# A change to a kernel

A Trainium2 kernel in raw Bass. Each change is traced through the code before it is run; then its result is given, and at the end why.

## The kernel

This version passes the check below. Lines that stand in the diff are not repeated here, as marked.

~~~python
import concourse.bass as bass
from concourse import mybir
from contextlib import ExitStack
def stencil_adapter_kernel(nc, x, dt_b, expert_id, A_grid, B_grid, down_W, down_b, up_W, up_b,
                           expert_W, expert_b, domain_emb, ln_gamma, ln_beta, out):
    fp32, i32 = mybir.dt.float32, mybir.dt.int32
    ALU, ACT, AX = mybir.AluOpType, mybir.ActivationFunctionType, mybir.AxisListType
    NB, S, DD = x.shape
    A, E = down_b.shape[0], expert_b.shape[0]
    P = 128
# ... lines 11 to 16 stand in the diff
    V_UPB, V_DOWNB = ROWS, ROWS + CB
    GRAD = (3.0, -3.0, 1.0, 0.0)
    GRAD2 = (4.0, -6.0, 4.0, -1.0)
    EDGE = (-3.0, 4.0, -1.0)
    x_v = x.rearrange("b (p t) d -> b p (t d)", t=T)
    out_v = out.rearrange("b (p t) d -> b p (t d)", t=T)
    grid_v = [g.rearrange("c (p t) d -> c p t d", t=T) for g in (A_grid, B_grid)]
    comb_dram = nc.dram_tensor("comb_dram", [ROWS, P, DD + CB], fp32, kind="Internal").ap()
    ctx = ExitStack()
    with ctx:
        def sb(name, shape, dt=fp32):
            return ctx.enter_context(nc.sbuf_tensor(name, shape, dt))
        def pb(name, shape):
            return ctx.enter_context(nc.psum_tensor(name, shape, fp32))
        def sem(name):
            return ctx.enter_context(nc.semaphore(name))
        c_xp, c_xm, c_yp, c_ym, c_c, c_z = (sb(n, [P, T, DD]) for n in ("c_xp", "c_xm", "c_yp", "c_ym", "c_c", "c_z"))
        c_yghost = sb("c_yghost", [P, 2, T, 4])
# ... lines 35 to 41 stand in the diff
        vecT = sb("vecT", [P, P])
# ... lines 43 to 48 stand in the diff
        U, V, Yp, Ym, C = (sb(n, [P, 2, T, H]) for n in ("U", "V", "Yp", "Ym", "C"))
        Z = sb("Z", [P, T, DD])
        D = sb("D", [P, T, H])
        yg_part = sb("yg_part", [P, 2, T, 4])
        de_part = sb("de_part", [P, 2, T, 3])
        xT = sb("xT", [P, CB, S])
        xbT = sb("xbT", [P, CB, S])
        hT = sb("hT", [A, S])
        comb = sb("comb", [P, 2, DD + CB])
        total = sb("total", [P, 4, 2])
        neg_mean = sb("neg_mean", [P, 4, 2])
        squares = sb("squares", [P, 4, 2])
        spent = sb("spent", [P, 2, DD])
        var = sb("var", [P, 4, 2])
# ... lines 63 to 73 stand in the diff
        upN = U[:, 1, :, :].rearrange("p t h -> p (t h)")[:, 0:DD]
        vec_a = V[:, 0, 0, 0:P]
        vec_b = V[:, 1, 0, 0:P]
        expert = sb("expert", [A, 2, A])
# ... lines 78 to 91 stand in the diff
        comb_stored = [sem(f"comb_stored{k}") for k in range(2)]
        stored = [sem(f"stored{n}") for n in range(4)]
# ... lines 94 to 101 stand in the diff
            with eng.Fori(LEAD // 2, NB // 2 - 1) as i:
                body(i * 2, 0)
                body(i * 2 + 1, 1)
            body(NB - 2, 0), body(NB - 1, 1)
        def pair_of(b, k, h, back):
            q = b * 2 + (h - back)
            return (q, (2 * k + h - back) % 4) if known(q, 0) else None
# ... lines 109 to 127 stand in the diff
                sp.dma_start(expert[:, k, :], expert_W[i * 2 + k]).then_inc(expert_in[k], 16)
            def comb_stores(i, k):
                sp.wait_ge(s["comb_sb_ready"], i * 2 + (k + 1))
                sp.dma_start(comb_dram[i * 2 + k], comb[:, k, :]).then_inc(comb_stored[k], 16)
            for k in range(2):
                expert_loads(0, k)
            with sp.Fori(1, E // 2) as i:
                for k in range(2):
                    expert_loads(i, k)
                    comb_stores(i - 1, k)
            for k in range(2):
                comb_stores(E // 2 - 1, k)
            for k in range(2):
                comb_stores(E // 2, k)
# ... lines 142 to 151 stand in the diff
                src = g[:, n, :, :].rearrange("p a d -> p (a d)")
                sp.dma_start(out_v[bass.ds(b2, 1), :, th * 2 * DD:(th + 1) * 2 * DD].rearrange("a p d -> p (a d)"),
                             src).then_inc(stored[n], 16)
# ... lines 155 to 166 stand in the diff
                            sp.wait_ge(s["out_ready"], (b - back) * 2 + (th + 1))
                            store_pair((b - back, th), (2 * (k - back) + th) % 4)
            all_batches(sp, body)
            for q in range(2 * NB - 5, 2 * NB):
                sp.wait_ge(s["out_ready"], q + 1)
                store_pair((q // 2, q % 2), q % 4)
            for n in range(4):
                sp.wait_ge(stored[n], 16 * (NB // 2))
        @block.gpsimd
        def _(pool):
            pool.memset(wide[:, :], 0.0).then_inc(s["seeded"], 1)
            for tile, value in ((minus_half, -0.5), (one_over_d, 1.0 / DD), (eps, EPS)):
                pool.memset(tile[:, :], value).then_inc(s["seeded"], 1)
# ... lines 180 to 201 stand in the diff
                pool.wait_ge(s["var_done"], q + 1)
                pool.tensor_tensor(out=var_eps[:, n, :], in0=var[:, n, :], in1=eps[:, :], op=ALU.add).then_inc(s["ve_done"], 1)
                pool.wait_ge(s["ve_done"], q + 1)
                pool.tensor_tensor(out=rstd[:, n, :], in0=var_eps[:, n, :], in1=minus_half[:, :], op=ALU.pow).then_inc(s["rstd_ready"], 1)
            def body(b, k):
                for h in range(2):
                    products(b, k, h)
            all_batches(pool, body)
            for q in range(2 * NB - 5, 2 * NB):
                inverse_deviation(q, q % 4)
        @block.scalar
# ... lines 213 to 219 stand in the diff
            act.wait_ge(s["zeroed"], 3)
            act.dma_start(vec_a[0:E, :], expert_b).then_inc(s["vecs_in"], 16)
            act.dma_start(vec_b[0:E, :], domain_emb).then_inc(s["vecs_in"], 16)
            act.dma_start(vec_b[KEEP0:KEEP0 + 1, :], domain_emb[0:1, :]).then_inc(s["vecs_in"], 16)
# ... lines 224 to 253 stand in the diff
                act.activation(comb[:, k, DD:DD + CB], biasT[:, :, bass.ds(i * 2 + k, 1)].rearrange("p c a -> p (c a)"), ACT.Copy)
                act.activation(comb[:, k, 0:DD], src, ACT.Copy).then_inc(s["comb_sb_ready"], 1)
            def comb_row(i, k):
                act.wait_ge(s["comb_ps_ready"], i * 2 + (k + 1))
                comb_out(i, k, y_ps[2 + k][:, :])
            for k in range(2):
                comb_row(0, k)
            with act.Fori(1, E // 2) as i:
                for k in range(2):
                    comb_row(i, k)
            for k in range(2):
                comb_out(E // 2, k, upT[:, :])
            def statistics(q, n):
                if known(q):
                    act.wait_ge(s["squares_done"], q * 2)
                for j in range(2):
                    act.wait_ge(s["y_ready"], q * 2 + (j + 1))
                    act.activation(spent[:, j, :], y_ps[2 * (n % 2) + j][:, :], ACT.Identity,
                                   accum_out=total[:, n, j:j + 1]).then_inc(s["total_done"], 1)
                act.wait_ge(s["total_done"], q * 2 + 2)
                act.activation(neg_mean[:, n, :], total[:, n, :], ACT.Copy, scale=-1.0 / DD).then_inc(s["mean_done"], 1)
                act.wait_ge(s["mean_done"], q + 1)
                for j in range(2):
                    act.activation(spent[:, j, :], y_ps[2 * (n % 2) + j][:, :], ACT.Square, bias=neg_mean[:, n, j:j + 1],
# ... lines 278 to 283 stand in the diff
                    act.wait_ge(s["h_ready"], b + 0)
                    act.wait_ge(s["xb_ready"], b * CB)
                for c in range(CB):
# ... lines 287 to 295 stand in the diff
                act.wait_ge(s["x_taken"], b * CB + CB)
# ... lines 297 to 308 stand in the diff
            pe.wait_ge(s["wide_ready"], 1)
            pe.wait_ge(s["down_in"], 16)
            for c in range(CB):
                last = pe.transpose(x_ps[0][:, c * P:c * P + P], downN[:, c * P:c * P + P], ident)
            last.then_inc(s["weights_t"], 1)
            pe.wait_ge(s["up_in"], 16)
            for c in range(CB):
# ... lines 316 to 322 stand in the diff
                last = pe.matmul(y_ps[0][:, c * P:c * P + ROWS], upT[:, c * P:c * P + P], vecT[:, 0:ROWS], start=True, stop=True)
            last.then_inc(s["bias_ps"], 1)
            def comb_row(i, k):
                pe.wait_ge(expert_in[k], i * 16 + 16)
                if known(i):
                    pe.wait_ge(s["comb_sb_ready"], i * 2 + (k - 1))
                pe.matmul(y_ps[2 + k][:, :], expert[:, k, :], upT[:, :], start=True, stop=True).then_inc(s["comb_ps_ready"], 1)
            for k in range(2):
                comb_row(0, k)
            with pe.Fori(1, E // 2) as i:
                for k in range(2):
                    comb_row(i, k)
            def stencil(b, k, h):
                if h == 0:
                    pe.wait_ge(f_in[k], batch_loads(b, k))
# ... lines 338 to 346 stand in the diff
                    for t in range(T):
                        add(f[:, k, t, cols], t, start=(t == 0))
                    for t in range(T):
                        add(C[:, h, t, loc], t)
                    for t in range(T):
                        add(Yp[:, h, t, loc], t)
                    for t in range(T):
                        add(Ym[:, h, t, loc], t)
                    for t in range(T):
                        add(U[:, h, t, loc], (t - 1) % T, shift_up if t == 0 else None)
                    for t in range(T):
# ... lines 358 to 364 stand in the diff
                for t in (2 * th, 2 * th + 1):
                    if t == 0:
                        pe.wait_ge(s["hid_ready"], b + 1)
                        pe.wait_ge(comb_in[k], batch_combs(b, k))
                        pe.wait_ge(s["xb_ready"], b * CB + CB)
                    if known(b):
                        pe.wait_ge(s["g_done"], (b - 1) * T + (t + 1))
                    pe.matmul(y_ps[t][:, :], hT[:, t * P:t * P + P], comb[:, k, 0:DD], start=True, stop=False, skip_group_check=True)
                    for c in range(CB):
# ... lines 374 to 392 stand in the diff
        @block.vector
        def _(dve):
            dve.memset(vec_a, 0.0).then_inc(s["zeroed"], 1)
# ... lines 396 to 407 stand in the diff
            dve.wait_ge(s["idx_step"], 3)
            dve.tensor_tensor(out=idx_w[:, 3, :], in0=idx_w[:, 0, :], in1=idx_w[:, 1, :], op=ALU.add).then_inc(s["idx_step"], 1)
            dve.wait_ge(s["idx_step"], 4)
# ... lines 411 to 417 stand in the diff
                    r = j if side == 0 else 3 - j
                    col = j if side == 0 else DD - 4 + j
                    sign = 1.0 if side == 0 else -1.0
                    w = c_yghost[:, side, :, j]
                    dve.tensor_scalar(w, c_yp[:, :, col], 0.5 * GRAD2[r], None, ALU.mult).then_inc(s["edge_ready"], 1)
                    n_edge += 1
                    if GRAD[r]:
                        dve.wait_ge(s["edge_ready"], n_edge)
# ... lines 426 to 463 stand in the diff
                                                  op0=ALU.mult, op1=ALU.mult))
                    step(dve.scalar_tensor_tensor(out=rb0[:, r, :], in0=rb0[:, r, :], scalar=w_grad2[:, r:r + 1], in1=rf[:, r, :],
# ... lines 466 to 478 stand in the diff
                    step(dve.tensor_scalar(e, z[:, col:col + 1], -sign * EDGE[0], None, ALU.mult))
                    settle()
                    for jj, wgt in ((j1, EDGE[1]), (j2, EDGE[2])):
# ... lines 482 to 488 stand in the diff
                dve.wait_ge(s["u_ready"], b + 1)
                if known(b):
                    dve.wait_ge(s["x_ready"], (b - 1) * CB + (2 * h + 2))
                z0, z1 = (0, H + 1) if h == 0 else (H + 1, DD)
                dve.tensor_tensor(out=Z[:, :, z0:z1], in0=u[:, k, :, z0:z1], in1=c_z[:, :, z0:z1], op=ALU.mult).then_inc(s["z_done"], 1)
# ... lines 494 to 500 stand in the diff
                else:
                    dve.tensor_tensor(out=D[:, :, 0:H - 1], in0=Z[:, :, H + 1:DD], in1=Z[:, :, H - 1:DD - 2], op=ALU.subtract).then_inc(s["d_done"], 1)
                dve.wait_ge(s["edge_parts"], n + 1)
# ... lines 504 to 515 stand in the diff
                for j in range(2):
                    dve.wait_ge(s["squares_done"], q * 2 + (j + 1))
                    dve.scalar_tensor_tensor(out=g[:, n, j, :], in0=y_ps[2 * (n % 2) + j][:, :], scalar=neg_mean[:, n, j:j + 1],
                                             in1=gamma[:, :], op0=ALU.add, op1=ALU.mult).then_inc(s["g_done"], 1)
            def finish(q, n):
                dve.wait_ge(s["rstd_ready"], q + 1)
                dve.wait_ge(s["g_done"], q * 2 + 2)
                for j in range(2):
                    last = dve.scalar_tensor_tensor(out=g[:, n, j, :], in0=g[:, n, j, :], scalar=rstd[:, n, j:j + 1], in1=beta[:, :],
                                                    op0=ALU.mult, op1=ALU.add)
                last.then_inc(s["out_ready"], 1)
            def norm_slot(b, k, h):
                for back, what in ((4, centre), (5, finish)):
                    q = pair_of(b, k, h, back)
                    if q:
                        what(*q)
            def body(b, k):
                for h in range(2):
                    row_terms(b, k, h)
                    if isinstance(b, int) and (b, h) == (0, 0):
                        row_ghosts()
                    norm_slot(b, k, h)
            dve.wait_ge(s["weights_t"], 2)
            all_batches(dve, body)
            for m in range(5):
                q = 2 * NB - 4 + m
                if q < 2 * NB:
                    centre(q, q % 4)
                finish(q - 1, (q - 1) % 4)
_INS = ['x', 'condB_dt', 'itok_B_0_15', 'L0_cond_A_grid', 'L0_cond_B_grid', 'L1_cond_down_W', 'L1_cond_down_b',
        'L1_cond_up_W', 'L1_cond_up_b', 'L1_cond_expert_W', 'L1_cond_expert_b', 'L1_cond_domain_emb',
        'L1_cond_ln_gamma', 'L1_cond_ln_beta']
def kernel(**inputs):
    import numpy as _np
    import concourse.bacc as _bacc
    from concourse import mybir as _mybir
    from concourse.bass_utils import run_bass_kernel_spmd as _run
    nc = _bacc.Bacc("TRN2", target_bir_lowering=False, num_devices=1)
    arrays, args = {}, []
    for name in _INS:
        a = _np.ascontiguousarray(inputs[name])
        arrays[f"in_{name}_dram"] = a
        args.append(nc.dram_tensor(f"in_{name}_dram", a.shape, _mybir.dt.from_np(a.dtype), kind="ExternalInput").ap())
    args.append(nc.dram_tensor("out_0_dram", inputs["x"].shape, _mybir.dt.float32, kind="ExternalOutput").ap())
    stencil_adapter_kernel(nc, *args)
    r = _run(nc, [arrays], core_ids=[0])
    return r.results[0]["out_0_dram"]
~~~

## The check

Each version is built for the chip and then run in the instruction-level simulator with its race detector on. The run must end, and the outputs must be finite and agree with the reference within bounds. A version can fail by a data race, a semaphore race, a deadlock, NaN or inf, wrong values, a read of memory that it has not written, or a refusal by the build. The simulator fills memory that was never written with NaN and refuses most reads of bytes that still belong to an earlier tile.

## Change 1, to the kernel above

~~~diff
--- before.py
+++ after.py
@@ -11,6 +11,7 @@
     T = S // P
     CB = DD // P
     H = DD // 2
+    EDGE_OPS = 20
     LEAD = 4
     EPS = 1e-5
     KEEP0, KEEPN, ROWS = E, E + 1, E + 2
@@ -35,7 +36,7 @@
         c_dedge = sb("c_dedge", [P, 2, T, 3])
         wide = sb("wide", [P, P + 4])
         ident, shift_up, shift_down = wide[:, 2:P + 2], wide[:, 3:P + 3], wide[:, 1:P + 1]
-        dts = sb("dts", [P, NB])
+        dts = sb("dts", [P, 2])
         gamma, beta = sb("gamma", [P, DD]), sb("beta", [P, DD])
         downT = sb("downT", [P, CB, A])
         upT = sb("upT", [A, DD])
@@ -43,6 +44,7 @@
         biasT = sb("biasT", [P, CB, ROWS])
         rows = sb("rows", [1, NB], i32)
         ghosts = sb("ghosts", [P, DD])
+        picks = sb("picks", [P, 2 * NB])
         minus_half, one_over_d, eps = (sb(n, [P, 2]) for n in ("minus_half", "one_over_d", "eps"))
         f = sb("f", [P, 2, T, DD])
         u = sb("u", [P, 2, T, DD])
@@ -63,11 +65,10 @@
         var_eps = sb("var_eps", [P, 4, 2])
         rstd = sb("rstd", [P, 4, 2])
         g = sb("g", [P, 4, 2, DD])
-        rf = sb("rf", [2 * NB, T, DD])
-        rb2 = sb("rb2", [2 * NB, T, DD])
-        ra0, rb0 = xT[0:2 * NB, :, :], xbT[0:2 * NB, :, :]
-        w_grad, w_grad2, w_z = (sb(n, [2 * NB, 4]) for n in ("w_grad", "w_grad2", "w_z"))
-        dt2 = sb("dt2", [2 * NB, 1])
+        rf, rb2 = (sb(n, [P, 2, DD]) for n in ("rf", "rb2"))
+        ra0, rb0 = xT[:, 0:2, :], xbT[:, 0:2, :]
+        w_grad, w_grad2, w_z = (sb(n, [P, 2]) for n in ("w_grad", "w_grad2", "w_z"))
+        dt2 = sb("dt2", [P, 1])
         halfX, halfY = g[:, 0:2, :, :], g[:, 2:4, :, :]
         flat = lambda v: v.rearrange("p a b d -> p (a b d)")
         downN = U[:, 0, :, :].rearrange("p t h -> p (t h)")[:, 0:DD]
@@ -78,14 +79,15 @@
         idx_i = sb("idx_i", [1, NB], i32)
         idx_w = sb("idx_w", [1, 4, NB])
         x_ps = [pb(f"x_ps{n}", [P, S]) for n in range(2)]
-        h_ps = pb("h_ps", [A, S])
+        u_ps = pb("u_ps", [P, T, H])
         y_ps = [pb(f"y_ps{n}", [P, DD]) for n in range(T)]
-        names = ("grid_in small_in border_in vecs_in zeroed seeded wide_ready down_in up_in "
-                 "half_ready coef_ready edge_ready weights_t weights_ready vec_sum vec_t vec_ready bias_ps bias_ready "
+        names = ("small_in border_in vecs_in zeroed seeded wide_ready down_in up_in "
+                 "half_ready sum_ready c_ready z_ready coef_ready edge_ready weights_t weights_ready vec_sum vec_t vec_ready bias_ps bias_ready "
                  "comb_ps_ready comb_sb_ready border_step ghosts_ready idx_step rows_ready "
-                 "u_ready z_done d_done xp_done edge_parts edges_done xm_done uv_done y_done "
+                 "picks_ready u_ready u_ps_ready z_done d_done xp_done edge_parts edges_done xm_done uv_done y_done "
                  "x_ready x_taken xb_ready h_ready hid_ready y_ready total_done mean_done squares_done g_done var_done ve_done rstd_ready out_ready")
         s = {n: sem(n) for n in names.split()}
+        grid_in = {n: sem(f"grid_in_{n}") for n in ("A0", "B0", "A1", "B1", "B2")}
         f_in = [sem(f"f_in{k}") for k in range(2)]
         comb_in = [sem(f"comb_in{k}") for k in range(2)]
         expert_in = [sem(f"expert_in{k}") for k in range(2)]
@@ -94,8 +96,9 @@
         def known(n, least=1):
             return not isinstance(n, int) or n >= least
         def batch_loads(b, k):
+            return (b - k) * 16 + 32
+        def batch_combs(b, k):
             return (b - k) * 8 + 16
-        batch_combs = batch_loads
         def all_batches(eng, body):
             for b in range(LEAD):
                 body(b, b % 2)
@@ -109,19 +112,24 @@
         block = ctx.enter_context(nc.Block())
         @block.sync
         def _(sp):
-            sp.dma_start(c_ym[:, :, :], grid_v[0][1]).then_inc(s["grid_in"], 16)
-            sp.dma_start(c_yp[:, :, :], grid_v[1][1]).then_inc(s["grid_in"], 16)
-            sp.dma_start(c_xp[:, :, :], grid_v[1][0]).then_inc(s["grid_in"], 16)
-            sp.dma_start(c_xm[:, :, :], grid_v[0][0]).then_inc(s["grid_in"], 16)
-            sp.dma_start(c_z[:, :, :], grid_v[1][2]).then_inc(s["grid_in"], 16)
+            sp.dma_start(c_xp[:, :, :], grid_v[1][0]).then_inc(grid_in["B0"], 16)
+            sp.dma_start(c_xm[:, :, :], grid_v[0][0]).then_inc(grid_in["A0"], 16)
+            sp.dma_start(c_yp[:, :, :], grid_v[1][1]).then_inc(grid_in["B1"], 16)
+            sp.dma_start(c_ym[:, :, :], grid_v[0][1]).then_inc(grid_in["A1"], 16)
             sp.dma_start(f[:, 0, :, :], x_v[0]).then_inc(f_in[0], 16)
+            sp.dma_start(dts[:, 0:1], dt_b[0:1].partition_broadcast(P)).then_inc(f_in[0], 16)
+            sp.dma_start(c_z[:, :, :], grid_v[1][2]).then_inc(grid_in["B2"], 16)
+            for m in range(2):
+                for side in range(2):
+                    r0 = 2 * m + (0, S - 4)[side]
+                    p0 = 2 * NB * m + NB * side
+                    p1 = p0 + NB
+                    sp.dma_start(rf[p0:p1, :, :], x[:, r0:r0 + 2, :]).then_inc(s["border_in"], 16)
+                    sp.dma_start(dt2[p0:p1, :], dt_b.rearrange("(b a) -> b a", a=1)).then_inc(s["border_in"], 16)
+                    for dst, src in ((ra0[p0:p1], A_grid[0]), (rb0[p0:p1], B_grid[0]), (rb2[p0:p1, :, :], B_grid[2])):
+                        sp.dma_start(dst, src[r0:r0 + 2, :].partition_broadcast(NB)).then_inc(s["border_in"], 16)
             sp.dma_start(f[:, 1, :, :], x_v[1]).then_inc(f_in[1], 16)
-            for side, r0 in ((0, 0), (1, S - 4)):
-                p0, p1 = side * NB, (side + 1) * NB
-                sp.dma_start(rf[p0:p1, :, :], x[:, r0:r0 + 4, :]).then_inc(s["border_in"], 16)
-                sp.dma_start(dt2[p0:p1, :], dt_b.rearrange("(b a) -> b a", a=1)).then_inc(s["border_in"], 16)
-                for dst, src in ((ra0[p0:p1], A_grid[0]), (rb0[p0:p1], B_grid[0]), (rb2[p0:p1, :, :], B_grid[2])):
-                    sp.dma_start(dst, src[r0:r0 + 4, :].partition_broadcast(NB)).then_inc(s["border_in"], 16)
+            sp.dma_start(dts[:, 1:2], dt_b[1:2].partition_broadcast(P)).then_inc(f_in[1], 16)
             def expert_loads(i, k):
                 if known(i):
                     sp.wait_ge(s["comb_ps_ready"], i * 2 + (k - 1))
@@ -142,10 +150,11 @@
             for k in range(2):
                 sp.wait_ge(comb_stored[k], 16 * (E // 2 + 1))
             sp.wait_ge(s["rows_ready"], 1)
-            def load_comb(b, k):
-                e = sp.value_load(rows[0:1, bass.ds(b, 1)], min_val=0, max_val=ROWS - 1)
+            def table_row(b):
+                return sp.value_load(rows[0:1, bass.ds(b, 1)], min_val=0, max_val=ROWS - 1)
+            def load_comb(e, k):
                 sp.dma_start(comb[:, k, :], comb_dram[bass.ds(e, 1), :, :].rearrange("a p d -> p (a d)")).then_inc(comb_in[k], 16)
-            load_comb(0, 0)
+            load_comb(table_row(0), 0)
             def store_pair(q, slot):
                 b2, th = q
                 n = slot
@@ -155,12 +164,15 @@
             def body(b, k):
                 last = isinstance(b, int) and b == NB - 1
                 if not last:
+                    e = table_row(b + 1)
                     if known(b):
+                        following = b + 1 if isinstance(b, int) else sp.snap(b + 1)
                         sp.wait_ge(s["x_ready"], b * CB)
-                        sp.dma_start(f[:, 1 - k, :, :], x_v[bass.ds(b + 1, 1), :, :].rearrange("a p d -> p (a d)")
+                        sp.dma_start(f[:, 1 - k, :, :], x_v[bass.ds(following, 1), :, :].rearrange("a p d -> p (a d)")
                                      ).then_inc(f_in[1 - k], 16)
+                        sp.dma_start(dts[:, 1 - k:2 - k], dt_b[bass.ds(following, 1)].partition_broadcast(P)).then_inc(f_in[1 - k], 16)
                         sp.wait_ge(s["y_ready"], b * T)
-                    load_comb(b + 1, 1 - k)
+                    load_comb(e, 1 - k)
                 if known(b, 2):
                     for back, th in ((3, 1), (2, 0)):
                         if known(b, back):
@@ -180,22 +192,28 @@
             pool.wait_ge(s["seeded"], 1)
             pool.affine_select(out=wide[:, :], in_=wide[:, :], compare_op=ALU.not_equal, fill=1.0,
                                base=2, pattern=[[-1, P + 4]], channel_multiplier=1).then_inc(s["wide_ready"], 1)
-            pool.wait_ge(s["coef_ready"], 6)
+            pool.wait_ge(s["half_ready"], 2)
+            pool.tensor_tensor(out=c_c[:, :, :], in0=halfX.rearrange("p a b d -> p (a b) d"), in1=halfY.rearrange("p a b d -> p (a b) d"),
+                               op=ALU.add).then_inc(s["sum_ready"], 1)
+            pool.wait_ge(s["coef_ready"], 4)
             pool.wait_ge(s["vec_t"], 1)
             def products(b, k, h):
                 J = slice(H * h, H * h + H)
                 pool.wait_ge(s["u_ready"], b + 1)
                 if known(b):
                     pool.wait_ge(s["x_ready"], (b - 1) * CB + (2 * h + 2))
-                pool.tensor_tensor(out=V[:, h, :, :], in0=u[:, k, :, J], in1=c_xm[:, :, J], op=ALU.mult).then_inc(s["xm_done"], 1)
+                a, lo, n = (1, 0, H - 1) if h == 0 else (0, H - 1, H)
+                pool.tensor_tensor(out=Ym[:, h, :, a:a + n], in0=u[:, k, :, lo:lo + n], in1=c_ym[:, :, lo:lo + n], op=ALU.mult)
                 q = pair_of(b, k, h, 5)
                 if q:
                     inverse_deviation(*q)
-                a, lo, n = (1, 0, H - 1) if h == 0 else (0, H - 1, H)
-                pool.tensor_tensor(out=Ym[:, h, :, a:a + n], in0=u[:, k, :, lo:lo + n], in1=c_ym[:, :, lo:lo + n], op=ALU.mult)
                 lo, n = (1, H) if h == 0 else (H + 1, H - 1)
-                pool.tensor_tensor(out=Yp[:, h, :, 0:n], in0=u[:, k, :, lo:lo + n], in1=c_yp[:, :, lo:lo + n], op=ALU.mult)
-                pool.tensor_tensor(out=C[:, h, :, :], in0=u[:, k, :, J], in1=c_c[:, :, J], op=ALU.mult).then_inc(s["y_done"], 1)
+                last = pool.tensor_tensor(out=Yp[:, h, :, 0:n], in0=u[:, k, :, lo:lo + n], in1=c_yp[:, :, lo:lo + n], op=ALU.mult)
+                if h == 0:
+                    if isinstance(b, int) and b == 0:
+                        pool.wait_ge(s["c_ready"], 1)
+                    last = pool.tensor_tensor(out=C[:, h, :, :], in0=u[:, k, :, J], in1=c_c[:, :, J], op=ALU.mult)
+                last.then_inc(s["y_done"], 1)
             def inverse_deviation(q, n):
                 pool.wait_ge(s["squares_done"], q * 2 + 2)
                 pool.tensor_tensor(out=var[:, n, :], in0=squares[:, n, :], in1=one_over_d[:, :], op=ALU.mult).then_inc(s["var_done"], 1)
@@ -213,7 +231,6 @@
         def _(act):
             act.dma_start(downN, down_W).then_inc(s["down_in"], 16)
             act.dma_start(upN.rearrange("p (c a) -> p c a", c=CB), up_W.rearrange("(c p) a -> p c a", p=P)).then_inc(s["up_in"], 16)
-            act.dma_start(dts[:, :], dt_b.partition_broadcast(P)).then_inc(s["small_in"], 16)
             act.dma_start(idx_i[:, :], expert_id.rearrange("(a b) -> a b", a=1)).then_inc(s["small_in"], 16)
             act.dma_start(gamma[:, :], ln_gamma.partition_broadcast(P)).then_inc(s["small_in"], 16)
             act.dma_start(beta[:, :], ln_beta.partition_broadcast(P)).then_inc(s["small_in"], 16)
@@ -224,30 +241,40 @@
             act.dma_start(vec_b[KEEPN:KEEPN + 1, :], domain_emb[E - 1:E, :]).then_inc(s["vecs_in"], 16)
             act.dma_start(vec_b[V_UPB:V_UPB + CB, :], up_b.rearrange("(c p) -> c p", p=P)).then_inc(s["vecs_in"], 16)
             act.dma_start(vec_b[V_DOWNB:V_DOWNB + 1, :], down_b.rearrange("(a p) -> a p", a=1)).then_inc(s["vecs_in"], 16)
-            act.wait_ge(s["grid_in"], 80)
+            act.wait_ge(grid_in["B0"], 16)
+            act.activation(flat(halfX), c_xp[:, :, :].rearrange("p t d -> p (t d)"), ACT.Copy, scale=0.5).then_inc(s["half_ready"], 1)
+            act.wait_ge(grid_in["B1"], 16)
             act.activation(flat(halfY), c_yp[:, :, :].rearrange("p t d -> p (t d)"), ACT.Copy, scale=0.5).then_inc(s["half_ready"], 1)
-            act.activation(flat(halfX), c_xp[:, :, :].rearrange("p t d -> p (t d)"), ACT.Copy, scale=0.5).then_inc(s["half_ready"], 1)
             def scale_by_dt(b, k):
                 act.wait_ge(f_in[k], batch_loads(b, k))
                 if known(b, 2):
                     act.wait_ge(s["uv_done"], (b - 1) * 2)
                     act.wait_ge(s["y_done"], (b - 1) * 2)
                 act.activation(u[:, k, :, :].rearrange("p t d -> p (t d)"), f[:, k, :, :].rearrange("p t d -> p (t d)"),
-                               ACT.Copy, scale=dts[:, bass.ds(b, 1)]).then_inc(s["u_ready"], 1)
+                               ACT.Copy, scale=dts[:, k:k + 1]).then_inc(s["u_ready"], 1)
+            def scale_half(b, k, h):
+                if known(b) or h:
+                    act.wait_ge(s["uv_done"], b * 2 + h)
+                act.activation(u_ps[:, :, :], f[:, k, :, H * h:H * h + H], ACT.Copy,
+                               scale=dts[:, k:k + 1]).then_inc(s["u_ps_ready"], 1)
+            scale_by_dt(0, 0)
+            scale_half(0, 0, 0)
+            act.wait_ge(s["edge_ready"], EDGE_OPS)
+            act.activation(c_z[:, :, :].rearrange("p t d -> p (t d)"), c_z[:, :, :].rearrange("p t d -> p (t d)"), ACT.Copy, scale=0.25).then_inc(s["z_ready"], 1)
+            act.wait_ge(s["sum_ready"], 1)
+            act.activation(c_c[:, :, :].rearrange("p t d -> p (t d)"), c_c[:, :, :].rearrange("p t d -> p (t d)"), ACT.Copy, scale=-2.0).then_inc(s["c_ready"], 1)
             act.wait_ge(s["weights_t"], 1)
             act.activation(downT[:, :, :].rearrange("p c a -> p (c a)"), x_ps[0][:, :], ACT.Copy).then_inc(s["weights_ready"], 1)
             act.wait_ge(s["weights_t"], 2)
             act.activation(upT[:, :], x_ps[1][:, :], ACT.Copy).then_inc(s["weights_ready"], 1)
             act.wait_ge(s["vec_t"], 1)
-            act.activation(vecT[:, :], h_ps[:, 0:P], ACT.Copy).then_inc(s["vec_ready"], 1)
+            act.activation(vecT[:, :], y_ps[1][:, 0:P], ACT.Copy).then_inc(s["vec_ready"], 1)
             act.wait_ge(s["vec_ready"], 1)
             act.wait_ge(s["bias_ps"], 1)
             for c in range(CB):
                 act.activation(biasT[:, c, :], y_ps[0][:, c * P:c * P + ROWS], ACT.Identity,
                                bias=vecT[:, V_UPB + c:V_UPB + c + 1]).then_inc(s["bias_ready"], 1)
             act.wait_ge(s["bias_ready"], CB)
-            act.wait_ge(s["small_in"], 64)
-            scale_by_dt(0, 0)
             def comb_out(i, k, src):
                 if known(i):
                     act.wait_ge(comb_stored[k], i * 16)
@@ -278,6 +305,9 @@
                                    accum_out=squares[:, n, j:j + 1]).then_inc(s["squares_done"], 1)
             def body(b, k):
                 last = isinstance(b, int) and b == NB - 1
+                scale_half(b, k, 1)
+                if known(b, 2):
+                    statistics((b - 2) * 2 + 1, (2 * k + 1) % 4)
                 if not last:
                     scale_by_dt(b + 1, 1 - k)
                 if known(b):
@@ -287,9 +317,12 @@
                     act.wait_ge(s["x_ready"], b * CB + (c + 1))
                     if isinstance(b, int) and b == 0 and c == 0:
                         act.wait_ge(s["ghosts_ready"], 1)
-                    act.activation(xT[:, c, :], x_ps[c % 2][:, :], ACT.Relu).then_inc(s["x_taken"], 1)
-                    if c == 1 and known(b):
-                        statistics((b - 1) * 2, (2 * (k - 1)) % 4)
+                    act.activation(xT[:, c, :], x_ps[(c + k) % 2][:, :], ACT.Relu).then_inc(s["x_taken"], 1)
+                    if c == 1:
+                        if known(b):
+                            statistics((b - 1) * 2, (2 * (k - 1)) % 4)
+                        if not last:
+                            scale_half(b + 1, 1 - k, 0)
                 act.wait_ge(comb_in[k], batch_combs(b, k))
                 if known(b):
                     act.wait_ge(s["y_ready"], b * T)
@@ -297,12 +330,10 @@
                 for c in range(CB):
                     act.activation(xbT[:, c, :], xT[:, c, :], ACT.Identity,
                                    bias=comb[:, k, DD + c:DD + c + 1]).then_inc(s["xb_ready"], 1)
-                if known(b):
-                    statistics((b - 1) * 2 + 1, (2 * (k - 1) + 1) % 4)
                 act.wait_ge(s["h_ready"], b + 1)
-                act.activation(hT[:, :], h_ps[:, :], ACT.Gelu, bias=vecT[:, V_DOWNB:V_DOWNB + 1]).then_inc(s["hid_ready"], 1)
+                act.activation(hT[:, :], x_ps[(CB + k) % 2][:, :], ACT.Gelu, bias=vecT[:, V_DOWNB:V_DOWNB + 1]).then_inc(s["hid_ready"], 1)
             all_batches(act, body)
-            for q in range(2 * NB - 2, 2 * NB):
+            for q in range(2 * NB - 3, 2 * NB):
                 statistics(q, q % 4)
         @block.tensor
         def _(pe):
@@ -316,7 +347,7 @@
                 last = pe.transpose(x_ps[1][:, c * P:c * P + P], upN[:, c * P:c * P + P], ident)
             last.then_inc(s["weights_t"], 1)
             pe.wait_ge(s["vec_sum"], 1)
-            pe.transpose(h_ps[:, 0:P], vec_a, ident).then_inc(s["vec_t"], 1)
+            pe.transpose(y_ps[1][:, 0:P], vec_a, ident).then_inc(s["vec_t"], 1)
             pe.wait_ge(s["weights_ready"], 2)
             pe.wait_ge(s["vec_ready"], 1)
             for c in range(CB):
@@ -338,9 +369,11 @@
                 pe.wait_ge(s["y_done"], b * 2 + (h + 1))
                 pe.wait_ge(s["uv_done"], b * 2 + (h + 1))
                 for c in (2 * h, 2 * h + 1):
-                    if known(b) or c >= 2:
+                    if c >= 2:
                         pe.wait_ge(s["x_taken"], b * CB + (c - 1))
-                    bank, cols, loc = x_ps[c % 2], slice(c * P, c * P + P), slice((c % 2) * P, (c % 2) * P + P)
+                    elif known(b):
+                        pe.wait_ge(*((s["x_taken"], b * CB), (s["hid_ready"], b + 0))[c])
+                    bank, cols, loc = x_ps[(c + k) % 2], slice(c * P, c * P + P), slice((c % 2) * P, (c % 2) * P + P)
                     def add(term, t_out, shift=None, start=False):
                         pe.matmul(bank[:, t_out * P:t_out * P + P], term, ident if shift is None else shift, start=start, stop=False,
                                   is_transpose=(shift is None), skip_group_check=True)
@@ -358,7 +391,7 @@
                         add(V[:, h, t, loc], (t + 1) % T, shift_down if t == T - 1 else None)
                     if isinstance(b, int) and b == 0 and c == 0:
                         pe.wait_ge(s["ghosts_ready"], 1)
-                    pick = wide[:, 2:P + 2].rearrange("p (s b) -> p b s", b=NB)[:, bass.ds(b, 1), 0:2].rearrange("p a s -> p (a s)")
+                    pick = picks[:, :].rearrange("p (s b) -> p b s", b=NB)[:, bass.ds(b, 1), :].rearrange("p a s -> p (a s)")
                     pe.matmul(bank[:, 0:S:S - 1], ghosts[:, cols], pick, start=False, stop=True,
                               skip_group_check=True).then_inc(s["x_ready"], 1)
             def up(b, k, th):
@@ -374,19 +407,17 @@
                         last = pe.matmul(y_ps[t][:, c * P:c * P + P], xbT[:, c, t * P:t * P + P], ident, start=False,
                                          stop=(c == CB - 1), is_transpose=True, skip_group_check=True)
                     last.then_inc(s["y_ready"], 1)
-            def down(b):
+            def down(b, k):
                 pe.wait_ge(s["x_taken"], b * CB + CB)
-                if known(b):
-                    pe.wait_ge(s["hid_ready"], b + 0)
                 for c in range(CB):
-                    last = pe.matmul(h_ps[:, :], downT[:, c, :], xT[:, c, :], start=(c == 0), stop=(c == CB - 1))
+                    last = pe.matmul(x_ps[(CB + k) % 2][:, :], downT[:, c, :], xT[:, c, :], start=(c == 0), stop=(c == CB - 1))
                 last.then_inc(s["h_ready"], 1)
             def body(b, k):
                 for h in range(2):
                     stencil(b, k, h)
                     if known(b):
                         up(b - 1, 1 - k, h)
-                down(b)
+                down(b, k)
             all_batches(pe, body)
             for th in range(2):
                 up(NB - 1, 1, th)
@@ -396,12 +427,15 @@
             dve.memset(vec_b, 0.0).then_inc(s["zeroed"], 1)
             dve.memset(ghosts[:, :], 0.0).then_inc(s["zeroed"], 1)
             for r in range(4):
+                p0, col = 2 * NB * (r // 2), slice(r % 2, r % 2 + 1)
                 for w, first, last, scale in ((w_grad, GRAD[r], -GRAD[3 - r], 0.5), (w_grad2, GRAD2[r], GRAD2[3 - r], 0.5),
                                               (w_z, GRAD[r], -GRAD[3 - r], 0.25)):
-                    dve.memset(w[0:NB, r:r + 1], first * scale)
-                    dve.memset(w[NB:2 * NB, r:r + 1], last * scale).then_inc(s["border_step"], 1)
+                    dve.memset(w[p0:p0 + NB, col], first * scale)
+                    dve.memset(w[p0 + NB:p0 + 2 * NB, col], last * scale).then_inc(s["border_step"], 1)
             n_border = [12]
-            dve.wait_ge(s["small_in"], 64)
+            dve.wait_ge(s["wide_ready"], 1)
+            dve.tensor_tensor(out=picks[:, :], in0=ident[:, 0:2 * NB], in1=ident[:, 2 * NB:4 * NB], op=ALU.add).then_inc(s["picks_ready"], 1)
+            dve.wait_ge(s["small_in"], 48)
             dve.tensor_scalar(idx_w[:, 0, :], idx_i[:, :], 0.0, float(E - 1), ALU.max, ALU.min).then_inc(s["idx_step"], 1)
             dve.tensor_scalar(idx_w[:, 1, :], idx_i[:, :], 0.0, float(KEEP0), ALU.is_lt, ALU.mult).then_inc(s["idx_step"], 1)
             dve.tensor_scalar(idx_w[:, 2, :], idx_i[:, :], float(E - 1), float(KEEPN - (E - 1)), ALU.is_gt, ALU.mult).then_inc(s["idx_step"], 1)
@@ -411,7 +445,18 @@
             dve.tensor_tensor(out=rows[:, :], in0=idx_w[:, 3, :], in1=idx_w[:, 2, :], op=ALU.add).then_inc(s["rows_ready"], 1)
             dve.wait_ge(s["vecs_in"], 96)
             dve.tensor_tensor(out=vec_a, in0=vec_a, in1=vec_b, op=ALU.add).then_inc(s["vec_sum"], 1)
-            dve.wait_ge(s["grid_in"], 80)
+            def grids(plus, minus, half, n):
+                hv = half.rearrange("p a b d -> p (a b) d")
+                dve.wait_ge(s["half_ready"], n + 1)
+                dve.scalar_tensor_tensor(out=plus[:, :, :], in0=minus[:, :, :], scalar=-0.5, in1=hv,
+                                         op0=ALU.mult, op1=ALU.add).then_inc(s["coef_ready"], 1)
+                dve.wait_ge(s["coef_ready"], 1 + 2 * n)
+                dve.scalar_tensor_tensor(out=minus[:, :, :], in0=minus[:, :, :], scalar=0.5, in1=hv,
+                                         op0=ALU.mult, op1=ALU.add).then_inc(s["coef_ready"], 1)
+            dve.wait_ge(grid_in["A0"], 16)
+            grids(c_xp, c_xm, halfX, 0)
+            dve.wait_ge(grid_in["A1"], 16)
+            dve.wait_ge(grid_in["B1"], 16)
             n_edge = 0
             for side in range(2):
                 for j in range(4):
@@ -426,38 +471,31 @@
                         dve.scalar_tensor_tensor(out=w, in0=c_ym[:, :, col], scalar=0.5 * sign * GRAD[r], in1=w,
                                                  op0=ALU.mult, op1=ALU.add).then_inc(s["edge_ready"], 1)
                         n_edge += 1
+            dve.wait_ge(s["edge_ready"], n_edge)
+            grids(c_yp, c_ym, halfY, 1)
+            dve.wait_ge(grid_in["B2"], 16)
+            for side in range(2):
                 for j in range(3):
                     r = j if side == 0 else 2 - j
                     col = j if side == 0 else DD - 3 + j
                     sign = 1.0 if side == 0 else -1.0
                     dve.tensor_scalar(c_dedge[:, side, :, j], c_z[:, :, col], 0.25 * sign * EDGE[r], None, ALU.mult).then_inc(s["edge_ready"], 1)
                     n_edge += 1
-            dve.wait_ge(s["edge_ready"], n_edge)
-            dve.scalar_tensor_tensor(out=c_c[:, :, :], in0=c_xp[:, :, :], scalar=-1.0, in1=c_yp[:, :, :],
-                                     op0=ALU.mult, op1=ALU.subtract).then_inc(s["coef_ready"], 1)
-            dve.tensor_scalar(c_z[:, :, :], c_z[:, :, :], 0.25, None, ALU.mult).then_inc(s["coef_ready"], 1)
-            dve.wait_ge(s["coef_ready"], 2)
-            for n, (plus, minus, half) in enumerate(((c_yp, c_ym, halfY), (c_xp, c_xm, halfX))):
-                dve.wait_ge(s["half_ready"], n + 1)
-                hv = half.rearrange("p a b d -> p (a b) d")
-                dve.scalar_tensor_tensor(out=plus[:, :, :], in0=minus[:, :, :], scalar=-0.5, in1=hv,
-                                         op0=ALU.mult, op1=ALU.add).then_inc(s["coef_ready"], 1)
-                dve.wait_ge(s["coef_ready"], 3 + 2 * n)
-                dve.scalar_tensor_tensor(out=minus[:, :, :], in0=minus[:, :, :], scalar=0.5, in1=hv,
-                                         op0=ALU.mult, op1=ALU.add).then_inc(s["coef_ready"], 1)
-            dve.wait_ge(s["coef_ready"], 6)
+            assert n_edge == EDGE_OPS
+            dve.wait_ge(s["edge_ready"], EDGE_OPS)
+            dve.wait_ge(s["coef_ready"], 4)
+            dve.wait_ge(s["z_ready"], 1)
             def row_ghosts():
-                R = 2 * NB
                 def step(ins):
                     ins.then_inc(s["border_step"], 1)
                     n_border[0] += 1
                 def settle():
                     dve.wait_ge(s["border_step"], n_border[0])
-                dve.wait_ge(s["border_in"], 160)
+                dve.wait_ge(s["border_in"], 20 * 16)
                 settle()
                 step(dve.tensor_scalar(rf[:, :, :], rf[:, :, :], dt2[:, :], None, ALU.mult))
                 settle()
-                for r in range(4):
+                for r in range(2):
                     step(dve.scalar_tensor_tensor(out=rb2[:, r, :], in0=rb2[:, r, :], scalar=w_z[:, r:r + 1], in1=rf[:, r, :],
                                                   op0=ALU.mult, op1=ALU.mult))
                     step(dve.scalar_tensor_tensor(out=ra0[:, r, :], in0=ra0[:, r, :], scalar=w_grad[:, r:r + 1], in1=rf[:, r, :],
@@ -466,13 +504,10 @@
                                                   op0=ALU.mult, op1=ALU.mult))
                 settle()
                 step(dve.tensor_tensor(out=ra0[:, :, :], in0=ra0[:, :, :], in1=rb0[:, :, :], op=ALU.add))
-                step(dve.tensor_tensor(out=rb2[:, 0:2, :], in0=rb2[:, 0:2, :], in1=rb2[:, 2:4, :], op=ALU.add))
-                settle()
-                step(dve.tensor_tensor(out=ra0[:, 0:2, :], in0=ra0[:, 0:2, :], in1=ra0[:, 2:4, :], op=ALU.add))
                 step(dve.tensor_tensor(out=rb2[:, 0, :], in0=rb2[:, 0, :], in1=rb2[:, 1, :], op=ALU.add))
                 settle()
                 step(dve.tensor_tensor(out=ra0[:, 0, :], in0=ra0[:, 0, :], in1=ra0[:, 1, :], op=ALU.add))
-                z, d = rb2[:, 0, :], rb2[:, 2, :]
+                z, d = rb2[:, 0, :], rb2[:, 1, :]
                 step(dve.tensor_tensor(out=d[:, 1:DD - 1], in0=z[:, 0:DD - 2], in1=z[:, 2:DD], op=ALU.subtract))
                 for col, j1, j2, sign in ((0, 1, 2, 1.0), (DD - 1, DD - 2, DD - 3, -1.0)):
                     e = d[:, col:col + 1]
@@ -482,7 +517,7 @@
                         step(dve.scalar_tensor_tensor(out=e, in0=z[:, jj:jj + 1], scalar=-sign * wgt, in1=e, op0=ALU.mult, op1=ALU.add))
                         settle()
                 dve.wait_ge(s["zeroed"], 3)
-                dve.tensor_tensor(out=ghosts[0:R, :], in0=ra0[:, 0, :], in1=d, op=ALU.add).then_inc(s["ghosts_ready"], 1)
+                dve.tensor_tensor(out=ghosts[:, :], in0=ra0[:, 0, :], in1=d, op=ALU.add).then_inc(s["ghosts_ready"], 1)
             def row_terms(b, k, h):
                 n = b * 2 + h
                 J = slice(H * h, H * h + H)
@@ -494,7 +529,6 @@
                 e4, e3 = ((0, 4), (0, 3)) if h == 0 else ((DD - 4, DD), (DD - 3, DD))
                 dve.tensor_tensor(out=yg_part[:, h, :, :], in0=u[:, k, :, e4[0]:e4[1]], in1=c_yghost[:, h, :, :], op=ALU.mult)
                 dve.tensor_tensor(out=de_part[:, h, :, :], in0=u[:, k, :, e3[0]:e3[1]], in1=c_dedge[:, h, :, :], op=ALU.mult).then_inc(s["edge_parts"], 1)
-                dve.tensor_tensor(out=U[:, h, :, :], in0=u[:, k, :, J], in1=c_xp[:, :, J], op=ALU.mult).then_inc(s["xp_done"], 1)
                 dve.wait_ge(s["z_done"], n + 1)
                 if h == 0:
                     dve.tensor_tensor(out=D[:, :, 1:H], in0=Z[:, :, 2:H + 1], in1=Z[:, :, 0:H - 1], op=ALU.subtract).then_inc(s["d_done"], 1)
@@ -504,12 +538,19 @@
                 ghost, edge = (Ym[:, h, :, 0:1], D[:, :, 0:1]) if h == 0 else (Yp[:, h, :, H - 1:H], D[:, :, H - 1:H])
                 dve.tensor_reduce(ghost, yg_part[:, h, :, :], AX.X, ALU.add)
                 dve.tensor_reduce(edge, de_part[:, h, :, :], AX.X, ALU.add).then_inc(s["edges_done"], 1)
+                dve.wait_ge(s["u_ps_ready"], n + 1)
+                if h == 1:
+                    if isinstance(b, int) and b == 0:
+                        dve.wait_ge(s["c_ready"], 1)
+                    dve.tensor_tensor(out=C[:, h, :, :], in0=u_ps[:, :, :], in1=c_c[:, :, J], op=ALU.mult)
+                dve.tensor_tensor(out=U[:, h, :, :], in0=u_ps[:, :, :], in1=c_xp[:, :, J], op=ALU.mult).then_inc(s["xp_done"], 1)
+                dve.tensor_tensor(out=u_ps[:, :, :], in0=u_ps[:, :, :], in1=c_xm[:, :, J], op=ALU.mult).then_inc(s["xm_done"], 1)
                 dve.wait_ge(s["d_done"], n + 1)
+                dve.wait_ge(s["edges_done"], n + 1)
                 dve.wait_ge(s["xp_done"], n + 1)
-                dve.wait_ge(s["edges_done"], n + 1)
                 dve.tensor_tensor(out=U[:, h, :, :], in0=U[:, h, :, :], in1=D[:, :, :], op=ALU.add)
                 dve.wait_ge(s["xm_done"], n + 1)
-                dve.tensor_tensor(out=V[:, h, :, :], in0=V[:, h, :, :], in1=D[:, :, :], op=ALU.subtract).then_inc(s["uv_done"], 1)
+                dve.tensor_tensor(out=V[:, h, :, :], in0=u_ps[:, :, :], in1=D[:, :, :], op=ALU.subtract).then_inc(s["uv_done"], 1)
             def centre(q, n):
                 if known(q, 4):
                     dve.wait_ge(stored[n], (q - n) * 4)
~~~

### Trace

1. Hunks in order.
 - `EDGE_OPS = 20` is added.
 - `dts` shrinks to [P, 2]. `picks` [P, 2*NB] is new.
 - `rf`, `rb2` become [P, 2, DD]. `ra0`, `rb0` alias all partitions of `xT`, `xbT`. The `w_*` tiles become [P, 2].
 - `h_ps` goes and `u_ps` [P, T, H] arrives in PSUM.
 - `grid_in` splits into five semaphores. `sum_ready`, `c_ready`, `z_ready`, `picks_ready`, `u_ps_ready` are new.
 - `batch_loads` counts 32 per load.
 - SP: load order, a dt load per batch, borders split by m and side, row register read early.
 - Pool: adds the half grids into `c_c`, drops V, and writes C only for h = 0.
 - ACT: `scale_half` is new, `scale_by_dt(0, 0)` moves forward, c_z and c_c are scaled, statistics are moved, banks rotate by k.
 - PE: bank rotation, vec transpose into `y_ps[1]`, `picks`, `down` into an x bank.
 - DVE: weights by partition, `picks`, `grids`, ghosts over all P. `row_terms` takes U, V and C for h = 1 from `u_ps`.

2. PSUM space. The slices show T = CB = 4 and H = 256. `x_ps` takes two banks and `y_ps` four. `u_ps` is 4·256·4 = 4096 bytes, two banks. The total is eight, exactly 16 KiB. SBUF shrinks: rf and rb2 lose half their rows, against 2*NB words for picks.

3. Is any row of `ghosts[:, :]` unwritten? The borders cover partitions 0 to 4·NB. `picks` reads `ident[:, 2 * NB:4 * NB]` of a P-column view, so 4·NB ≤ 128. The value of NB is not printed. With NB = 32 all rows are covered; a smaller NB would leave rows of `rf`, `rb2`, `ra0` and `rb0` unwritten. The partition splits at NB, 2·NB and 3·NB fit 32. This stays a small residual doubt.

4. Does the edge count match? Per side, j = 0..3 gives four products plus three for non-zero GRAD, so 7, and 14 for both sides. The EDGE loop adds 6. The sum is 20 = `EDGE_OPS`. ACT waits for 20 and scales c_z; DVE then waits `z_ready` 1. ACT reaches that point after only `f_in[0]`, so no cycle forms.

5. Coefficients. Pool waits `half_ready` 2, writes 0.5·xp + 0.5·yp, and ACT multiplies by -2.0, giving the old -(xp + yp). `grids` for X increments coef to 2, and for Y waits 1 + 2 = 3, ending at 4. c_xp is overwritten after `half_ready` 1, which is the ACT read of it. c_yp is overwritten after `half_ready` 2 and after the edge reads. These close.

6. Loads. Slot k receives 32 increments per batch, f and dts. For b = 2, k = 0 the wait is 64; for b = 3, k = 1 it is also 64. The reload of slot 1-k waits `x_ready` b·CB, which lies behind the uv_done of batch b-1, hence behind its `scale_half` reads.

7. X banks. Stencil c uses (c+k)%2 and `down` uses bank k. Batch 0: c = 0..3 use banks 0, 1, 0, 1 and down uses 0. Batch 1: c = 0 uses bank 1, waiting `x_taken` 4; c = 1 uses bank 0, waiting `hid_ready` 1, the Gelu read of bank 0. `down` waits for all of batch b to be taken. No bank conflict.

8. `u_ps`. `scale_half(b, k, h)` waits `uv_done` 2b+h, that is, every DVE use of the previous half. DVE waits `u_ps_ready` n+1 with n = 2b+h. ACT issues (0,0), (0,1), (1,0), (1,1), matching n = 0, 1, 2, 3. Each DVE operation has one PSUM input and writes fp32, which the Trainium skill's PSUM page allows. The in-place xm product is settled by `xm_done` n+1 before V.

9. Middle trip, deadlock question. At b = 6 ACT waits uv_done 13, from DVE's h = 0. It then runs statistics of q = 9, whose y_ready comes from up(4, 1) in PE body 5. `up(5, 1)` needs the centre of q = 9, done by DVE at (6, 1). The first is behind PE, and the second follows ACT's early statistics. At the end, q = 2·NB-3 onward remains for ACT, since its last body did 2·NB-5 and 2·NB-4. No cycle is visible.

10. The moved write of V. Its bytes have an earlier use: `vec_a = V[:, 0, 0, 0:P]` and `vec_b = V[:, 1, 0, 0:P]`. PE reads vec_a in `pe.transpose(y_ps[1][:, 0:P], vec_a, ident).then_inc(s["vec_t"], 1)`. Before the change Pool was the first writer of V, and it stood behind `pool.wait_ge(s["vec_t"], 1)`. Now DVE writes V: `dve.tensor_tensor(out=V[:, h, :, :], in0=u_ps[:, :, :], in1=D[:, :, :], op=ALU.subtract)`. At h = 0 this covers vec_a. Does DVE wait on vec_t, directly or through another engine?

11. DVE's waits before that write at n = 0, in order: `small_in`, `vecs_in`, half_ready, the grid semaphores, edge_ready, coef_ready 4, z_ready 1, `weights_t` 2, u_ready 1, z_done 1, edge_parts 1, u_ps_ready 1, d_done, edges_done, xp_done, xm_done. The done counters and edge_parts are DVE's own.
 - `weights_t` 2 comes from PE's upN transposes, which are issued before the vec_a transpose. It orders U's aliases only.
 - u_ready 1 and u_ps_ready 1 now come from `scale_by_dt(0, 0)` and `scale_half(0, 0, 0)`, placed on ACT before `act.wait_ge(s["vec_t"], 1)`. Formerly scale_by_dt(0, 0) sat after that wait, so u_ready would have carried the order.
 - z_ready also precedes ACT's vec_t wait, and so does c_ready, which is waited only at h = 1.
 - half_ready and sum_ready lie ahead of Pool's vec_t wait.

12. So PE's read of vec_a after weights_t and DVE's V write at (0, 0) have no chain between them. DVE's own `vec_sum` increment lets PE start, but nothing returns. The Trainium skill's overview says the engines run independently and need semaphores between them, so long DVE work in between is timing, not order. Were DVE early, the bias vectors would be corrupted. Pool's remaining vec_t wait no longer guards any V write. The lines of `row_terms` are printed in full, so no unseen wait can stand there.

13. Remaining places. C at h = 1 is written by DVE ahead of uv_done, which PE waits for; c_ready is waited at b = 0. `y_ps[1]` is read by ACT before vec_ready, and PE's later use follows its vec_ready wait. `picks` is written before DVE's ghosts, and PE's first pick follows `ghosts_ready`. These hold.

14. Weighing: counts, banks and values agree in the printed lines. The fault is the unordered DVE write of V over the bytes that PE reads as vec_a. The missing edge exists on every schedule, so the race detector should report it first. The forecast is a data race.

Verdict before the run: it fails with a data race (chance of passing: 12 in 100).

### Result

The version failed with a data race.

~~~text
RaceCondition: Single-core race (core 0)
WRITE(V) without proper synchronization with prior op READ(V) which is PE instruction #9, but this WRITE is only synchronized with PE instructions through #8.
Prior Instruction I-1175 :  PE Matmult wait:S[vec_sum]>=1 out=[dt.float32@y_ps1_set:[[512, 128], [1, 128]]] in=[dt.float32@wide_set+2:[[132, 128], [1, 128]], dt.float32@V_set:[[2048, 128], [1, 128]]] start_tensor_calc=True stop_tensor_calc=True is_transpose=True tile_size=(128, 128) tile_position=(0, 0)  update:S[vec_t]++1
Current Instruction I-2510 : DVE TensorTensor wait:S[xm_done]>=1 out=[dt.float32@V_set:[[2048, 128], [1, 1024]]] in=[dt.float32@u_ps_set:[[1024, 128], [1, 1024]], dt.float32@D_set:[[1024, 128], [1, 1024]]] op=AluOpType.subtract  update:S[uv_done]++1
~~~

## Trying a fix

Steps 10 to 12 of the trace found this fault. The message's READ(V) is I-1175, the PE transpose of vec_a that waits for vec_sum and increments vec_t; its WRITE(V) is I-2510, DVE's subtract under xm_done. DVE is synchronized only through PE instruction #8, while the read is #9.

~~~diff
--- before.py
+++ after.py
@@ -578,4 +578,5 @@
                     norm_slot(b, k, h)
             dve.wait_ge(s["weights_t"], 2)
+            dve.wait_ge(s["vec_t"], 1)
             all_batches(dve, body)
             for m in range(5):
~~~

The new wait stands before every DVE write of V and is met by the transpose's own vec_t increment, so the read comes first. It adds no cycle: PE needs vec_sum, which DVE issues much earlier, and its loads and wide_ready do not need row_terms. vec_b is read only by DVE itself. No count or space changes. The printed waits on u_ps, C, g and the x banks hold; left-out lines and a hidden second fault remain the risk. Chance of passing: 85 in 100.

The patched version passed the check.

The run confirms that the added wait ends the race and lets the check pass; the patched version was not run on a chip. It cures the fault and gives up only DVE's freedom to start its batches before the transpose ends. The forecast's "before every DVE write of V" is false: `dve.memset(vec_a, 0.0)` and the `vec_sum` addition write those bytes earlier, rightly before the read. Pool's `vec_t` wait stays, guarding no V write.

## Why change 1 failed

The rule is that of the Trainium skill's overview: engines are independent, and only semaphores order them. Before the change Pool's first V write stood behind its `vec_t` wait, and DVE followed through `xm_done`; `u_ready` carried the same order through ACT. On a chip an early DVE write would corrupt the bias vectors. PE can start that transpose long before DVE arrives, so corruption may be rare (not run).

The trace in hindsight. The forecast was right, and steps 10 to 12 reached the reported pair. Step 4 is false where it says "ACT reaches that point after only `f_in[0]`": ACT also waits `zeroed` 3, `grid_in["B0"]` and `grid_in["B1"]`; still no cycle. Step 11's list, said to be "in order", omits `wide_ready` 1 and the `idx_step` waits, and places half_ready before the grid semaphores, though `grid_in["A0"]` comes first; none carries the order. Step 10's "Before the change Pool was the first writer of V" is true only of the batches: DVE's memsets, the ACT loads and the `vec_sum` addition wrote V during setup. Step 3's doubt rested on NB, which is not printed; the patched version keeps those lines and passed, so the tested shape leaves no unwritten rows. That pass also leaves the closings in steps 7 to 9 and 13 uncontradicted.

To carry over. When a change moves the first write of a buffer that also serves as setup scratch to another engine, or moves a producer ahead of a wait, list what the new writer waits on and check that some wait, directly or through another engine, orders its write after the last scratch read.
